# A change to a kernel

A Trainium2 kernel in raw Bass. Each change is traced through the code before it is run; then its result is given, and at the end why.

## The inputs

From the reference program:

~~~python
kernel_name = 'mk_cond_seq_d2_seqx_r4_4821d2'
~~~

The reference program's inputs, by name, type and shape:

~~~text
x: float32 [8, 512, 256]
cond_256: float32 [8, 64]
L0_cond_norm_w: float32 [256, 64]
L0_cond_up_w: float32 [2048, 256]
L0_cond_down_w: float32 [256, 1024]
L1_cond_attn_gamma_w: float32 [256, 64]
L1_cond_attn_beta_w: float32 [256, 64]
L1_cond_W_q: float32 [256, 256]
L1_cond_W_k: float32 [256, 256]
L1_cond_W_v: float32 [256, 256]
L1_cond_W_o: float32 [256, 256]
L1_cond_attn_alpha_w: float32 [256, 64]
L1_cond_ffn_gamma_w: float32 [256, 64]
L1_cond_ffn_beta_w: float32 [256, 64]
L1_cond_gate_w: float32 [1024, 256]
L1_cond_hidden_w: float32 [1024, 256]
L1_cond_out_w: float32 [256, 1024]
L1_cond_out_b: float32 [256]
L1_cond_ffn_alpha_w: float32 [256, 64]
~~~

## The kernel

This version passes the check below. Parts that the changes do not touch are left out, as marked.

~~~python
import concourse.bass as bass
from concourse import mybir
from contextlib import ExitStack
def cond_seq_kernel(nc, x_tok, xT, condT, vec_wT, up_wT, down_wT, wqT, wkT, wvT, woT, gate_wT, hidden_wT,
                    out_wT, out_b, out):
    f32 = mybir.dt.float32
    f32r = mybir.dt.float32r
    bf16 = mybir.dt.bfloat16
    ALU = mybir.AluOpType
    ACT = mybir.ActivationFunctionType
    AX = mybir.AxisListType
    P = 128
    B = condT.shape[1]
    C = condT.shape[0]
    D = vec_wT.shape[2]
    KD = D // P
    S = xT.shape[0] * P // B
    T = S // P
    FF = down_wT.shape[0]
    KF = FF // P
    NH = gate_wT.shape[1] // P
    HD = 16
    G = 4
    J = 4
    W = 512
    EPS = 1e-6
    ROUND = 1.5 * 2.0 ** 23
    QMAX = 127.0
    PARTS = ((0, 0), (0, 1), (1, 0))
    ROWS = 3 * HD
# ... lines 31 to 38 stand in the diff
            return nc.dram_tensor(name, shape, f32, kind="Internal").ap()
        x1_dram = dram("x1_spill", (B, T, P, D))
        xa_dram = dram("xa_spill", (B, T, P, KD, P))
        alpha_dram = dram("alpha_spill", (B, 3 * D))
        single = [ctx.enter_context(nc.psum_tensor(f"bank{i}", [P, W], f32)) for i in range(6)]
        raw_pair = ctx.enter_context(nc.psum_tensor("raw_pair", [P, 2, W], f32))
        psum = [s[:] for s in single] + [raw_pair[:, half, :] for half in range(2)]
        par = sb(ctx, "par", [P, B, 5 * KD])
        SCALE0, AGAM, ABET, FGAM, FBET = (KD * n for n in range(5))
        ident = sb(ctx, "ident", [P, P])
        identb = sb(ctx, "identb", [P, P], bf16)
        minus_half = sb(ctx, "minus_half", [P, T])
        wdeq = sb(ctx, "wdeq", [P, 1])
        gate_w = [sb(ctx, f"gate_w{i}", [P, KD, NH * P], f32r) for i in range(2)]
        hidden_w = [sb(ctx, f"hidden_w{i}", [P, KD, NH * P], f32r) for i in range(2)]
        out_w = [sb(ctx, f"out_w{i}", [P, NH, D], f32r) for i in range(2)]
        wq = [sb(ctx, f"wq{i}", [P, KD, D], f32r) for i in range(2)]
        wk = [sb(ctx, f"wk{i}", [P, KD, D], f32r) for i in range(2)]
        wv = [sb(ctx, f"wv{i}", [P, KD, D], f32r) for i in range(2)]
# ... lines 58 to 79 stand in the diff
        wscale = sb(phase1, "wscale", [P, 1])
        small_loaded = sem("small_loaded")
        down_loaded = sem("down_loaded")
        weight_loaded = [sem(f"weight_loaded{i}") for i in range(7)]
        ostage_zeroed = sem("ostage_zeroed")
# ... lines 85 to 88 left out
        par_ready = sem("par_ready")
        wdeq_ready = sem("wdeq_ready")
        high_done = sem("high_done")
        vectors_done = sem("vectors_done")
        alpha_done = sem("alpha_done")
        alpha_stored = sem("alpha_stored")
        down_steps = sem("down_steps")
        mean_summed = sem("mean_summed")
        late = [(q_st, wq, wqT), (k_st, wk, wkT), (v_st, wv, wvT), (o_st, wo, woT),
                (hidden_st, hidden_w, hidden_wT), (out_st, out_w, out_wT), (gate_st, gate_w, gate_wT)]
        WO = 3
        CHUNKS = [slice(FF, FF + W), slice(0, W), slice(FF + W, FF + 2 * W), slice(W, 2 * W)]
# ... lines 101 to 112 left out
        gelu_done = sem("gelu_done")
        h_done = sem("h_done")
        scale_steps = sem("scale_steps")
        dequant_done = sem("dequant_done")
# ... lines 117 to 119 left out
        qT_copied = sem("qT_copied")
        down_done = sem("down_done")
        x1_done = sem("x1_done")
        x1_stored = [sem(f"x1_stored{t}") for t in range(T)]
# ... lines 124 to 128 left out
        xa_done = sem("xa_done")
        xa_stored = [sem(f"xa_stored{s}") for s in range(2)]
# ... lines 131 to 136 left out
        ones_ready = sem("ones_ready")
        stack_ones = sem("stack_ones")
# ... lines 139 to 143 left out
        pair_free = [sem("bank_a_free"), sem("bank_b_free")]
# ... lines 145 to 178 left out
        def credited(s, value):
            return value + CREDIT1.get(s, CREDIT2.get(s, 0))
        def live(tile, lag):
            return tile is None or 0 <= tile - lag < B * T
# ... lines 183 to 192 left out
        h = sb(phase1, "h", [P, FF])
        amax = sb(phase1, "amax", [P, 4])
        dequant = sb(phase1, "dequant", [P, 2])
        h_rounded = sb(phase1, "h_rounded", [P, FF])
        h_q = sb(phase1, "h_q", [P, 2, FF], bf16)
        qT = sb(phase1, "qT", [P, FF], bf16)
# ... lines 199 to 201 left out
        ms2 = sb(phase1, "ms2", [P, 1])
        rstd2 = sb(phase1, "rstd2", [P, 1])
        xn = sb(phase1, "xn", [P, D])
        xa = sb(phase1, "xa", [P, 2, KD, P])
        gate_bank = psum[0:2]
# ... lines 207 to 213 stand in the diff
        def load_tile(sp, b, t, tile):
            if live(tile, 0):
                b, t, n = back(b, t, 0)
                sp.wait_ge(x1_done, credited(x1_done, n - 3))
                sp.dma_start(xt[:, t, :], x_tok[b, t * P:(t + 1) * P, :]).then_inc(xt_loaded[t], 16)
                sp.wait_ge(x_scaled, credited(x_scaled, n - 1))
                sp.dma_start(xk[:, t % 2, :, :], xT[n, :, :, :]).then_inc(xk_loaded[t % 2], 16)
        def act_tile(act, b0, t0, tile):
            def act_gelu(j):
# ... lines 223 to 225 left out
                act.wait_ge(h_done, credited(h_done, 2 * n + j - 1))
                nc.scalar.activation(gelu[:, j, :], gate_bank[j][:], ACT.Gelu, scale=rstd[:, t % 2:t % 2 + 1]) \
                    .then_inc(gelu_done, 1)
            if live(tile, UP):
                act_gelu(0)
            if live(tile, 0):
# ... lines 232 to 235 left out
                for k in range(KD):
                    last = nc.scalar.activation(xs[:, k, :], xk[:, t % 2, k, :], ACT.Copy,
                                                scale=cur_scale[:, k:k + 1])
                last.then_inc(x_scaled, 1)
# ... lines 240 to 245 left out
            if live(tile, DOWN):
# ... lines 247 to 249 left out
                nc.scalar.activation(qT[:], tr_bank[:, 0:FF], ACT.Copy).then_inc(qT_copied, 1)
            if live(tile, NORM):
                b, t, m = back(b0, t0, NORM)
                act.wait_ge(x1_done, credited(x1_done, m + 1))
                act.wait_ge(ms2_done, credited(ms2_done, m))
                act.dma_start(x1_dram[b, t, :, :], x1t[:, t, :]).then_inc(x1_stored[t], 16)
                nc.scalar.activation(square_junk2[:], x1t[:, t, :], ACT.Square, accum_out=ss2[:]) \
                    .then_inc(square2_done, 1)
            if live(tile, STORE):
                b, t, m = back(b0, t0, STORE)
                act.wait_ge(xa_done, credited(xa_done, m + 1))
                act.dma_start(xa_dram[b, t, :, :, :], xa[:, t % 2, :, :]).then_inc(xa_stored[t % 2], 16)
        def pool_tile(pool, b0, t0, tile):
            if live(tile, 0):
# ... lines 264 to 266 left out
                nc.gpsimd.tensor_tensor(xs_part[1][:, t % 2, :, :], xs[:], xs_part[0][:, t % 2, :, :].bitcast(f32),
                                        ALU.subtract).then_inc(x_split, 1)
                pool.wait_ge(gelu_done, credited(gelu_done, 2 * n - 2))
                pool.wait_ge(h_done, credited(h_done, 2 * n - 2))
# ... lines 271 to 273 left out
            if live(tile, NORM):
                b, t, m = back(b0, t0, NORM)
                if tile is None or m > 0:
# ... lines 277 to 279 left out
        def pe_tile(pe, b0, t0, tile):
            def up(j, bank, col, free, full):
# ... lines 282 to 284 left out
                for i, (a, m, k) in enumerate(steps):
                    last = nc.tensor.matmul(bank[j][:], xs_part[a][:, t % 2, k, :],
                                            up_w[m][:, k, col + j * W:col + (j + 1) * W],
                                            start=(i == 0), stop=(i == len(steps) - 1))
                last.then_inc(full, 1)
            def up_gate(j):
                up(j, gate_bank, FF, gelu_done, up_gate_done)
            def up_value(j):
                up(j, val_bank, 0, h_done, up_val_done)
            if live(tile, UP):
                pe.wait_ge(x_split, credited(x_split, back(b0, t0, UP)[2] + 1))
                up_gate(0)
                up_value(0)
                up_gate(1)
            if live(tile, STORE):
# ... lines 300 to 307 stand in the diff
                pe.wait_ge(quantised, credited(quantised, m + 1))
                pe.wait_ge(qT_copied, credited(qT_copied, m))
                for k in range(KF):
                    last = nc.tensor.transpose(tr_bank[:, k * P:(k + 1) * P], h_q[:, t % 2, k * P:(k + 1) * P],
                                               identb[:])
                last.then_inc(q_transposed, 1)
# ... lines 314 to 316 left out
            if live(tile, DOWN):
                b, t, m = back(b0, t0, DOWN)
                pe.wait_ge(qT_copied, credited(qT_copied, m + 1))
                if tile == DOWN:
                    pe.wait_ge(down_steps, 6)
                pe.wait_ge(x1_done, credited(x1_done, m))
                for k in range(KF):
                    last = nc.tensor.matmul(down_bank[:, 0:D], qT[:, k * P:(k + 1) * P], down_q[:, k, :],
                                            start=(k == 0), stop=(k == KF - 1))
                last.then_inc(down_done, 1)
        def dve_tile(dve, b0, t0, tile):
# ... lines 328 to 339 left out
            def gate(j):
                b, t, n = back(b0, t0, UP)
                dve.wait_ge(up_val_done, 2 * n + j + 1)
                dve.wait_ge(gelu_done, credited(gelu_done, 2 * n + j + 1))
                nc.vector.scalar_tensor_tensor(h[:, j * W:(j + 1) * W], val_bank[j][:],
                                               rstd[:, t % 2:t % 2 + 1], gelu[:, j, :], ALU.mult, ALU.mult) \
                    .then_inc(h_done, 1)
# ... lines 347 to 349 left out
                gate(1)
            if live(tile, STORE):
                b, t, m = back(b0, t0, STORE)
                dve.wait_ge(xn_transposed, credited(xn_transposed, m + 1))
# ... lines 354 to 360 stand in the diff
            if live(tile, UP):
                b, t, n = back(b0, t0, UP)
                dve.wait_ge(h_done, credited(h_done, 2 * n + 2))
                nc.vector.tensor_reduce(amax[:, 0:1], h[:], AX.X, ALU.max, apply_absolute_value=True) \
# ... lines 365 to 383 left out
            if live(tile, NORM):
# ... lines 385 to 387 left out
                nc.vector.tensor_scalar(xn[:], x1t[:, t, :], rstd2[:], None, ALU.mult).then_inc(xn_done, 1)
# ... lines 389 to 394 left out
            if live(tile, DOWN):
# ... lines 396 to 398 left out
                if tile is None or m >= T:
                    dve.wait_ge(x1_stored[t], credited(x1_stored[t], b * 16))
                nc.vector.scalar_tensor_tensor(x1t[:, t, :], down_bank[:, 0:D], dequant[:, t % 2:t % 2 + 1],
                                               xt[:, t, :], ALU.mult, ALU.add).then_inc(x1_done, 1)
        def load_up_sp(sp):
            src = up_wT.rearrange("(k p) n -> p k n", p=P)
            for i, cols in enumerate(CHUNKS):
                sp.dma_start(up_st[:, :, cols], src[:, :, cols]).then_inc(up_loaded[i], 16)
        def load_down_sp(sp):
            sp.dma_start(down_st[:], down_wT.rearrange("(k p) n -> p k n", p=P)).then_inc(down_loaded, 16)
        def store_alphas_sp(sp):
            sp.wait_ge(alpha_done, 3)
            sp.dma_start(alpha_dram, alpha_sb[:].rearrange("b a n -> b (a n)")).then_inc(alpha_stored, 16)
        def load_late_sp(sp, numbers):
            for n in numbers:
                dst, _, src = late[n]
                if n != WO:
                    sp.dma_start(dst[:], src.rearrange("(k p) n -> p k n", p=P)).then_inc(weight_loaded[n], 16)
                    continue
                sp.wait_ge(ostage_zeroed, 1)
                wo_rows = woT.rearrange("(g j d) n -> j d g n", g=G, j=J)
                for j in range(J):
                    sp.dma_start(o_st[32 * j:32 * j + HD, :, :], wo_rows[j]).then_inc(weight_loaded[n], 16)
        def load_small_act(act):
            act.dma_start(cond_sb[:], condT).then_inc(small_loaded, 16)
            act.dma_start(vec_w[:], vec_wT).then_inc(small_loaded, 16)
            act.dma_start(outb_sb[:], out_b.partition_broadcast(B)).then_inc(small_loaded, 16)
        def up_high_act(act):
            for i, cols in enumerate(CHUNKS):
                act.wait_ge(up_loaded[i], 16)
                nc.scalar.activation(up_w[0][:, :, cols], up_st[:, :, cols], ACT.Copy).then_inc(up_high, 1)
        def late_high_act(act, numbers):
            for n in numbers:
                src, dst, _ = late[n]
                act.wait_ge(weight_loaded[n], 64 if n == WO else 16)
                nc.scalar.activation(dst[0][:], src[:], ACT.Copy).then_inc(high_done, 1)
        def load_xa_sp(sp, c):
            sp.dma_start(x_in[:], xa_dram[c].rearrange("t p k n -> p t k n")).then_inc(xa_loaded, 16)
        def split_xa_act(act, c, v_use=None):
            act.wait_ge(xa_loaded, (c + 1) * 16)
            if v_use is not None:
                for m in range(2):
                    act.wait_ge(pair_free[m], credited(pair_free[m], v_use + 1))
            nc.scalar.activation(xa_part[0][:].rearrange("p k (t n) -> p t k n", t=T), x_in[:], ACT.Copy) \
                .then_inc(q_in_high, 1)
        def split_xa_pool(pool, c):
            pool.wait_ge(q_in_high, c + 1)
# ... lines 446 to 455 stand in the diff
            nc.gpsimd.memset(ones[:], 1.0).then_inc(consts_ready, 1)
            nc.gpsimd.memset(ident[:], 0.0).then_inc(consts_ready, 1)
            nc.gpsimd.memset(identb[:], 0.0).then_inc(consts_ready, 1)
            nc.gpsimd.memset(minus_half[:], -0.5).then_inc(consts_ready, 1)
            pool.wait_ge(consts_ready, 4)
            for m in (ident, identb):
                nc.gpsimd.affine_select(out=m[:], in_=m[:], compare_op=ALU.not_equal, fill=1.0, base=0,
                                        pattern=[[-1, P]], channel_multiplier=1).then_inc(consts_ready, 1)
            nc.gpsimd.memset(o_st[:], 0.0).then_inc(ostage_zeroed, 1)
        def vectors_pe(pe):
            pe.wait_ge(small_loaded, 16 * 3)
            for v in range(5):
                for k in range(KD):
                    last = nc.tensor.matmul(psum[7][:, (v * KD + k) * B:(v * KD + k + 1) * B],
                                            vec_w[:, v, k * P:(k + 1) * P], cond_sb[:], start=True, stop=True)
            last.then_inc(vectors_done, 1)
            for v in range(2):
                last = nc.tensor.matmul(psum[6][0:B, v * D:(v + 1) * D], cond_sb[:], vec_w[:, 5 + v, :],
                                        start=True, stop=True)
            last.then_inc(vectors_done, 1)
        def mean_pe(pe):
            pe.wait_ge(consts_ready, 6)
            pe.wait_ge(down_steps, 1)
            nc.tensor.matmul(psum[5][:, 0:1], ones[:], absum[:], start=True, stop=True).then_inc(mean_summed, 1)
        def vectors_dve(dve):
            dve.wait_ge(vectors_done, 1)
            vectors = psum[7][:, 0:5 * KD * B].rearrange("p (v b) -> p b v", b=B)
            nc.vector.tensor_scalar(par[:, :, 0:KD], vectors[:, :, 0:KD], 1.0, None, ALU.add).then_inc(par_ready, 1)
            nc.vector.tensor_copy(par[:, :, KD:], vectors[:, :, KD:]).then_inc(par_ready, 1)
        def alphas_dve(dve):
            dve.wait_ge(vectors_done, 2)
            dve.wait_ge(small_loaded, 16 * 3)
            nc.vector.tensor_copy(alpha_sb[:, 0:2, :], psum[6][0:B, :].rearrange("b (a n) -> b a n", a=2)) \
                .then_inc(alpha_done, 1)
            dve.wait_ge(alpha_done, 1)
            nc.vector.tensor_tensor(alpha_sb[:, 2, :], alpha_sb[:, 1, :], outb_sb[:], ALU.mult) \
                .then_inc(alpha_done, 2)
        def up_low_dve(dve):
            for i, cols in enumerate(CHUNKS):
                dve.wait_ge(up_high, i + 1)
                nc.vector.tensor_tensor(up_w[1][:, :, cols], up_st[:, :, cols], up_w[0][:, :, cols].bitcast(f32),
                                        ALU.subtract).then_inc(up_low, 1)
        def down_mean_dve(dve):
            dve.wait_ge(down_loaded, 16)
            nc.vector.tensor_reduce(absum[:], down_st[:], AX.XY, ALU.add, apply_absolute_value=True) \
                .then_inc(down_steps, 1)
            dve.wait_ge(mean_summed, 1)
            nc.vector.tensor_scalar(mean[:], psum[5][:, 0:1], 1.0 / (FF * D), 1e-5, ALU.mult, ALU.max) \
                .then_inc(down_steps, 1)
            dve.wait_ge(down_steps, 2)
            nc.vector.tensor_scalar(wdeq[:], mean[:], 1.0 / QMAX, None, ALU.mult).then_inc(wdeq_ready, 1)
            nc.vector.reciprocal(wscale[:], mean[:]).then_inc(down_steps, 1)
            dve.wait_ge(wdeq_ready, 1)
        def down_quantised_dve(dve):
            dve.wait_ge(down_steps, 3)
            nc.vector.tensor_scalar(down_st[:], down_st[:], wscale[:], 1.0, ALU.mult, ALU.min) \
                .then_inc(down_steps, 1)
            dve.wait_ge(down_steps, 4)
            nc.vector.tensor_scalar(down_st[:], down_st[:], -1.0, ROUND, ALU.max, ALU.add) \
# ... lines 515 to 533 stand in the diff
            elif n == 2:
                load_down_sp(sp)
                load_late_sp(sp, (0, 1, 2, 3))
            elif n == 3:
                store_alphas_sp(sp)
# ... lines 539 to 571 stand in the diff
                vectors_dve(dve)
                dve.wait_ge(par_ready, 2)
            elif n == 1:
                down_mean_dve(dve)
# ... lines 576 to 617 stand in the diff
        ss3 = sb(ctx, "ss3", [P, T])
# ... lines 619 to 625 stand in the diff
        o_bank = psum[5]
        SOFTMAX_SCALE = HD ** -0.5
        HALF = T // 2
        RAWS = 2 * T
        AHEAD = RAWS + 3
        HALVES = 2 * G * T
        SHIFTS = 8 * 16
        STACK = 12 * 16
        RESERVED = NH - 2
        def staging(m, w):
            if m == 0:
# ... lines 637 to 658 stand in the diff
            eng.dma_start((q_stack, k_stack)[w][64 * half + HD * r:64 * half + HD * (r + 1), G * m:G * m + G, :]
                          .bitcast(f32), staging(m, w)[part][64 * half:64 * half + 64, :].bitcast(f32)) \
                .then_inc(stacked[m], 16)
        def stack_sp(sp, m, uses, scores=None, x1_of=None):
            for w, rows in ((0, range(ROWS // HD)), (1, range(ROWS // HD - 2))):
                if w == 1 and x1_of is not None:
                    sp_x1(sp, x1_of, 1)
                sp.wait_ge(pair_free[w], credited(pair_free[w], uses[w] + 1))
                if scores is not None:
                    sp.wait_ge(score_full, scores)
                for half in range(2):
                    for r in rows:
                        stack_dma(sp, m, w, half, r)
        def stack_act(act, m, half, use, scores=None):
            act.wait_ge(pair_free[1], credited(pair_free[1], use + 1))
            if scores is not None:
                act.wait_ge(score_full, scores)
            for r in range(ROWS // HD - 2, ROWS // HD):
                stack_dma(act, m, 1, half, r)
        def v_pe(pe, c, m, use):
            pe.wait_ge(q_in_low, credited(q_in_low, c + 1))
            pe.wait_ge(pair_free[m], credited(pair_free[m], use))
            for t in range(HALF):
                tok = (m * HALF + t) * P
                for i, (a, wp, k) in enumerate(PROJECTION):
                    last = nc.tensor.matmul(ab[m][:, t * D:(t + 1) * D], xa_part[a][:, k, tok:tok + P],
                                            wv[wp][:, k, :], start=(i == 0), stop=(i == 5))
            last.then_inc(pair_full[m], 1)
        def v_dve(dve, c, m, use):
            dve.wait_ge(pv_done, credited(pv_done, c * 16))
            dve.wait_ge(pair_full[m], use + 1)
            nc.vector.tensor_scalar(v_ext[:, m * HALF:(m + 1) * HALF, :, 0:HD],
                                    ab[m][:].rearrange("p (t h d) -> p t h d", t=HALF, d=HD), 1.0, None, ALU.mult) \
                .then_inc(pair_free[m], 1)
        def raw_at(b, n):
            return b + n // (RAWS * G), n % (RAWS * G) // RAWS, n % RAWS
        def raw_pe(pe, b, g, e, half):
            slot, qt = 2 * g + e // T, e % T
            if half == 1:
                if e == 0 and g % 2 == 0:
                    pe.wait_ge(stacked[g // 2], (b + 1) * STACK)
                pe.wait_ge(raw_read, credited(raw_read, b * (RAWS * G) + (RAWS * g + e)))
            rows = slice(64 * half, 64 * half + ROWS)
            mm = nc.tensor.matmul(raw_pair[:, half, :], q_stack[rows, slot, qt * P:(qt + 1) * P],
                                  k_stack[rows, slot, :], start=True, stop=True)
            if half == 0:
                mm.then_inc(raw_full, 1)
        def maximum_dve(dve, b, g, e):
            dve.wait_ge(raw_full, b * (RAWS * G) + (RAWS * g + e + 1))
            nc.vector.reduce_max(rowmax[:, e:e + RAWS + 1:RAWS], raw_pair[:], AX.X).then_inc(raw_read, 1)
        def shift_dve(dve, b, g):
            n = J * T
            dve.wait_ge(raw_read, credited(raw_read, b * (RAWS * G) + RAWS * (g + 1)))
            nc.vector.tensor_scalar(shift[:, 0:n], rowmax[:], -1.0, None, ALU.mult).then_inc(shift_high, 1)
            dve.wait_ge(shift_high, b * G + (g + 1))
            nc.vector.scalar_tensor_tensor(shift[:, n:2 * n], rowmax[:], -1.0, shift[:, 0:n].bitcast(f32), ALU.mult,
                                           ALU.subtract).then_inc(shift_low, 1)
            dve.wait_ge(shift_low, b * G + (g + 1))
            dve.wait_ge(shift_loaded, credited(shift_loaded, (b * G + g) * SHIFTS))
            nc.vector.transpose(shift_rows[:], shift[:].bitcast(f32)).then_inc(shift_turned, 1)
        def shift_sp(sp, b, g):
            sp.wait_ge(shift_turned, b * G + (g + 1))
            for part in range(2):
                row = ROWS + part
                dst = q_stack[row:row + 65:64, 2 * g:2 * g + 2, :].rearrange("h s (q i r) -> h s q i r", q=T, r=32)
                for i in range(P // 32):
                    first = 32 * i + J * T * part
                    sp.dma_start(dst[:, :, :, i, :].bitcast(f32), shift_rows[first:first + J * T, :]) \
                        .then_inc(shift_loaded, 16)
        def score_pe(pe, b, g, kt, j):
            half, slot = j % 2, 2 * g + j // 2
            c = 16 * g + J * kt + j
            pe.wait_ge(exp_done, credited(exp_done, b * 64 + (c - 2 if c >= 3 else 0)))
            if kt == 0 and j == 0:
                pe.wait_ge(shift_loaded, credited(shift_loaded, (b * G + (g + 1)) * SHIFTS))
            rows = slice(64 * half, 64 * half + SROWS)
            nc.tensor.matmul(score_bank[c % 3][:], k_stack[rows, slot, kt * P:(kt + 1) * P], q_stack[rows, slot, :],
                             start=True, stop=True).then_inc(score_full, 1)
        def exp_act(act, b, g, kt, j):
# ... lines 738 to 741 left out
            nc.scalar.activation(probs[:, (kt % 2) * J + j, :], score_bank[c % 3][:], ACT.Exp).then_inc(exp_done, 1)
        def values_pe(pe, b, g, kt, v_use=None):
            if v_use is not None:
                m = kt // HALF
                pe.wait_ge(pair_free[m], credited(pair_free[m], v_use + 1))
            pe.wait_ge(exp_done, credited(exp_done, b * 64 + (16 * g + J * (kt + 1))))
            if kt == 0:
                pe.wait_ge(o_read, credited(o_read, b * G + g))
            for j in range(J):
                last = nc.tensor.matmul(o_bank[32 * j:32 * j + HD + 1, :], v_ext[:, kt, J * g + j, :],
                                        probs[:, (kt % 2) * J + j, :], start=(kt == 0), stop=(kt == T - 1))
            last.then_inc(pv_done, 1)
# ... lines 754 to 760 left out
        def divide_dve(dve, b, g):
            blocks = o_tok[:].rearrange("p (q d) -> p q d", d=32)
            dve.wait_ge(o_read, credited(o_read, b * G + (g + 1)))
            nc.vector.reciprocal(inv_sum[:], blocks[:, :, HD:HD + 1]).then_inc(norm_steps, 1)
            dve.wait_ge(norm_steps, b * (2 * G) + (2 * g + 1))
            nc.vector.tensor_tensor(blocks, blocks, inv_sum[:].broadcast_to([P, S // 32, 32]), ALU.mult) \
                .then_inc(norm_steps, 1)
        def turn_dve(dve, b, g):
            dve.wait_ge(norm_steps, b * (2 * G) + (2 * g + 2))
            dve.wait_ge(on_low, credited(on_low, b * G + g))
            nc.vector.transpose(o_sb[:], o_tok[:]).then_inc(on_done, 1)
        def normalise_act(act, b, g, staged, wo_use=None):
            act.wait_ge(on_done, b * G + (g + 1))
            if wo_use is not None:
                act.wait_ge(pair_free[1], credited(pair_free[1], wo_use + 1))
            if g == 2:
                act.wait_ge(stacked[0], staged * STACK)
            nc.scalar.activation(split[:, g, :], o_sb[:], ACT.Copy).then_inc(on_high, 1)
        def normalise_pool(pool, b, g):
            pool.wait_ge(on_high, b * G + (g + 1))
# ... lines 781 to 788 left out
        def wo_pe(pe, c, t, use):
            m = t // HALF
            if t == 0:
                pe.wait_ge(on_low, credited(on_low, c * G + G))
            if t % HALF == 0:
                pe.wait_ge(pair_free[m], credited(pair_free[m], use))
            steps = [(a, wp, g) for g in range(G) for a, wp in PARTS]
            for i, (a, wp, g) in enumerate(steps):
                last = nc.tensor.matmul(ab[m][:, (t % HALF) * D:(t % HALF + 1) * D],
# ... lines 798 to 813 left out
        def squares_act(act, c, m):
            act.wait_ge(x2_done[m], credited(x2_done[m], c + 1))
            for t in range(m * HALF, (m + 1) * HALF):
                last = nc.scalar.activation(scratch[m][:, (t % HALF) * D:(t % HALF + 1) * D], x2[:, t, :], ACT.Square,
# ... lines 818 to 825 left out
        def normed_dve(dve, c, splits):
            dve.wait_ge(rstd3_done, c + 1)
            dve.wait_ge(q_in_low, credited(q_in_low, splits))
            for t in range(T):
                last = nc.vector.tensor_scalar(xn3[:, t, :], x2[:, t, :], rstd3[:, t:t + 1], None, ALU.mult)
# ... lines 831 to 836 left out
        def xf_pe(pe, c, use):
            pe.wait_ge(xn3_done, c + 1)
            for k in reversed(range(KD)):
                pe.wait_ge(pair_free[k], credited(pair_free[k], use[k]))
                for t in range(T):
                    last = nc.tensor.transpose(ab[k][:, t * P:(t + 1) * P], xn3[:, t, k * P:(k + 1) * P], ident[:])
# ... lines 843 to 861 left out
        def hidden_pe(pe, c, n, f, use):
            pe.wait_ge(f_in_low, credited(f_in_low, KD * (c + 1)))
            pe.wait_ge(pair_free[n], credited(pair_free[n], use + f))
            weight = (gate_w, hidden_w)[n]
            for i, (a, wp, k) in enumerate(PROJECTION):
                last = nc.tensor.matmul(ab[n][:], weight[wp][:, k, f * P:(f + 1) * P], xf_part[a][:, k, :],
# ... lines 868 to 893 left out
        def out_pe(pe, c, t, half, use):
# ... lines 895 to 900 left out
            for i in range(half * n, half * n + n):
                a, wp, f = steps[i]
                last = nc.tensor.matmul(ab[m][:, (t % HALF) * D:(t % HALF + 1) * D], hid[a][:, f, t * P:(t + 1) * P],
# ... lines 904 to 995 left out
        def act_batch(act, b, u, ffn, following):
            table, at = plan(ffn, following), uses(ffn, following)[0]
            staged = b + 2 if following else b + 1
# ... lines 999 to 1113 left out
        def sp_batch(sp, b, u, ffn, following):
# ... lines 1115 to 1117 left out
            if following:
# ... lines 1119 to 1121 left out
                load_xa_sp(sp, b + 1)
            if ffn:
                sp_x1(sp, b - 1, 0)
            stack_sp(sp, 1, both(u, at["qk1"]), None, b - 1 if ffn else None)
# ... lines 1126 to 1129 left out
            if following:
                stack_sp(sp, 0, both(u, at["qk0"]), b * 64 + 32)
            shift_sp(sp, b, 3)
            if following:
                shift_sp(sp, b + 1, 0)
            if ffn:
# ... lines 1136 to 1145 stand in the diff
                sp_x1(sp, B - 1, m)
            sp_falpha(sp, B - 1)
            sp_store(sp, B - 1)
# ... lines 1149 to 1160 stand in the diff
                squares_act(act, B - 1, m)
            xf_act(act, B - 1, (END + 1, END + 1))
            for f in range(NH):
# ... lines 1164 to 1170 stand in the diff
            rstd_pool(pool, B - 1)
            xf_pool(pool, B - 1)
            bias_pool(pool, B - 1)
            for f in range(NH):
                product_pool(pool, B - 1, f)
# ... lines 1176 to 1186 stand in the diff
                wo_pe(pe, B - 1, t, END)
            xf_pe(pe, B - 1, (END + 1, END + 1))
            for f in range(NH):
                for n in range(2):
                    hidden_pe(pe, B - 1, n, f, END + 2)
            for pieces in OUT_PIECES:
# ... lines 1193 to 1208 stand in the diff
                wo_dve(dve, B - 1, m, END)
                x2_dve(dve, B - 1, m, END)
            mean_dve(dve, B - 1)
            normed_dve(dve, B - 1, B)
            xf_dve(dve, B - 1, (END + 1, END + 1))
            for f in range(NH):
                gate_dve(dve, B - 1, f)
                product_dve(dve, B - 1, f, END + 2)
            for m in range(2):
                out_dve(dve, B - 1, m, END + 2 + NH)
        def phase2_program(eng, before, batch, after):
            before(eng)
            batch(eng, 0, BEFORE, False, True)
            with eng.Fori(0, B - 2) as i:
                batch(eng, i + 1, i * USES_LOOP + (BEFORE + USES_FIRST), True, True)
            batch(eng, B - 1, BEFORE + USES_FIRST + (B - 2) * USES_LOOP, True, False)
            after(eng)
        with nc.Block() as block:
            @block.sync
            def _(sp):
                phase2_program(sp, sp_before, sp_batch, sp_after)
            @block.scalar
            def _(act):
                phase2_program(act, act_before, act_batch, act_after)
            @block.gpsimd
            def _(pool):
                phase2_program(pool, pool_before, pool_batch, pool_after)
            @block.tensor
            def _(pe):
                phase2_program(pe, pe_before, pe_batch, pe_after)
            @block.vector
            def _(dve):
                phase2_program(dve, dve_before, dve_batch, dve_after)
# ... lines 1242 to 1272 left out
~~~

## The check

Each version is built for the chip and then run in the instruction-level simulator with its race detector on. The run must end, and the outputs must be finite and agree with the reference within bounds. A version can fail by a data race, a semaphore race, a deadlock, NaN or inf, wrong values, a read of memory that it has not written, or a refusal by the build. The simulator fills memory that was never written with NaN and refuses most reads of bytes that still belong to an earlier tile.

## Change 1, to the kernel above

~~~diff
--- before.py
+++ after.py
@@ -31,8 +31,8 @@
     SROWS = ROWS + 2
     ctx = ExitStack()
     with ctx:
-        def sb(stack, name, shape, dt=f32):
-            return stack.enter_context(nc.sbuf_tensor(name, shape, dt))
+        def sb(stack, name, shape, dt=f32, side="left"):
+            return stack.enter_context(nc.sbuf_tensor(name, shape, dt, side=side))
         def sem(name):
             return ctx.enter_context(nc.semaphore(name))
         def dram(name, shape):
@@ -58,22 +58,30 @@
         wo = [sb(ctx, f"wo{i}", [P, G, D], f32r) for i in range(2)]
         x_in = sb(ctx, "x_in", [P, T, KD, P])
         xa_part = [sb(ctx, f"xa_part{i}", [P, KD, S], f32r) for i in range(2)]
+        staged = ExitStack()
+        up_st = sb(staged, "up_st", [P, KD, 2 * FF], side="right")
+        down_st = sb(staged, "down_st", [P, KF, D], side="right")
+        vec_w = sb(staged, "vec_w", [C, 7, D], side="right")
+        alpha_sb = sb(staged, "alpha_sb", [B, 3, D], side="right")
+        outb_sb = sb(staged, "outb_sb", [B, D], side="right")
+        q_st = sb(staged, "q_st", [P, KD, D], side="right")
+        k_st = sb(staged, "k_st", [P, KD, D], side="right")
+        v_st = sb(staged, "v_st", [P, KD, D], side="right")
+        o_st = sb(staged, "o_st", [P, G, D], side="right")
+        staged.close()
+        q_stack = sb(ctx, "q_stack", [P, 2 * G, S], f32r, side="right")
+        k_stack = sb(ctx, "k_stack", [P, 2 * G, S], f32r, side="right")
+        split = sb(ctx, "split", [P, 8, S], f32r, side="right")
+        rowmax = sb(ctx, "rowmax", [P, J * T])
+        shift = sb(ctx, "shift", [P, 2 * J * T], f32r)
+        shift_rows = sb(ctx, "shift_rows", [P, 2 * J * T])
         phase1 = ExitStack()
         up_w = [sb(phase1, f"up_w{i}", [P, KD, 2 * FF], f32r) for i in range(2)]
         down_q = sb(phase1, "down_q", [P, KF, D], bf16)
-        up_st = sb(phase1, "up_st", [P, KD, 2 * FF])
-        down_st = sb(phase1, "down_st", [P, KF, D])
         gate_st = down_st[:].rearrange("p (k a) n -> p k (a n)", k=KD)
         hidden_st = up_st[:, 0, :].rearrange("p (k n) -> p k n", k=KD)
         out_st = up_st[:, 1, :].rearrange("p (k n) -> p k n", k=NH)
-        q_st = sb(phase1, "q_st", [P, KD, D])
-        k_st = sb(phase1, "k_st", [P, KD, D])
-        v_st = sb(phase1, "v_st", [P, KD, D])
-        o_st = sb(phase1, "o_st", [P, G, D])
         cond_sb = sb(phase1, "cond_sb", [C, B])
-        vec_w = sb(phase1, "vec_w", [C, 7, D])
-        outb_sb = sb(phase1, "outb_sb", [B, D])
-        alpha_sb = sb(phase1, "alpha_sb", [B, 3, D])
         ones = sb(phase1, "ones", [P, P])
         absum = sb(phase1, "absum", [P, 1])
         mean = sb(phase1, "mean", [P, 1])
@@ -207,7 +215,8 @@
         val_bank = psum[2:4]
         tr_bank = psum[4][:].bitcast(bf16)
         down_bank = psum[5]
-        xn_bank = psum[6]
+        def normed_bank(tile):
+            return psum[0] if tile is not None and tile > B * T else psum[6]
         UP, DOWN, NORM, STORE = 1, 2, 3, 4
         def back(b, t, lag):
             return b + (t - lag) // T, (t - lag) % T, b * T + (t - lag)
@@ -300,8 +309,11 @@
                 b, t, m = back(b0, t0, STORE)
                 pe.wait_ge(xn_done, m + 1)
                 pe.wait_ge(xa_done, credited(xa_done, m))
+                bank = normed_bank(tile)
+                if tile is not None and tile > B * T:
+                    pe.wait_ge(gelu_done, credited(gelu_done, 2 * B * T))
                 for k in range(KD):
-                    last = nc.tensor.transpose(xn_bank[:, k * P:(k + 1) * P], xn[:, k * P:(k + 1) * P], ident[:])
+                    last = nc.tensor.transpose(bank[:, k * P:(k + 1) * P], xn[:, k * P:(k + 1) * P], ident[:])
                 last.then_inc(xn_transposed, 1)
             if live(tile, DOWN):
                 b, t, m = back(b0, t0, DOWN)
@@ -354,7 +366,7 @@
                 if tile is None or m >= 2:
                     dve.wait_ge(xa_stored[t % 2], credited(xa_stored[t % 2], (b * 2 + t // 2) * 16))
                 for k in range(KD):
-                    last = nc.vector.tensor_scalar(xa[:, t % 2, k, :], xn_bank[:, k * P:(k + 1) * P],
+                    last = nc.vector.tensor_scalar(xa[:, t % 2, k, :], normed_bank(tile)[:, k * P:(k + 1) * P],
                                                    par[:, b, AGAM + k:AGAM + k + 1],
                                                    par[:, b, ABET + k:ABET + k + 1], ALU.mult, ALU.add)
                 last.then_inc(xa_done, 1)
@@ -446,10 +458,13 @@
             nc.gpsimd.tensor_tensor(xa_part[1][:].rearrange("p k (t n) -> p t k n", t=T), x_in[:],
                                     xa_part[0][:].rearrange("p k (t n) -> p t k n", t=T).bitcast(f32),
                                     ALU.subtract).then_inc(q_in_low, 1)
-        def late_low(eng, ops, n):
+        def late_low(pool, n, part=0, parts=1):
             src, dst, _ = late[n]
-            eng.wait_ge(high_done, n + 1)
-            ops.tensor_tensor(dst[1][:], src[:], dst[0][:].bitcast(f32), ALU.subtract)
+            rows = src.shape[1] // parts
+            rows = slice(part * rows, (part + 1) * rows)
+            pool.wait_ge(high_done, n + 1)
+            return nc.gpsimd.tensor_tensor(dst[1][:, rows, :], src[:, rows, :], dst[0][:, rows, :].bitcast(f32),
+                                           ALU.subtract)
         def constants_pool(pool):
             for s, value in list(CREDIT1.items()) + list(CREDIT2.items()):
                 nc.gpsimd.sem_inc(s, value)
@@ -515,19 +530,25 @@
                 .then_inc(down_steps, 1)
             dve.wait_ge(down_steps, 5)
             nc.vector.tensor_scalar(down_q[:], down_st[:], ROUND, None, ALU.subtract).then_inc(down_steps, 1)
-        def phase1_program(eng, tile_step, before, between=lambda eng: None):
-            for t in range(T):
-                before(eng, t)
-                tile_step(eng, 0, t, t)
-            between(eng)
-            with eng.Fori(1, B) as b:
+        LAST = (B - 1) * T
+        PEELED = 3
+        def phase1_program(eng, tile_step, before):
+            for n in range(PEELED * T):
+                before(eng, n)
+                tile_step(eng, n // T, n % T, n)
+            with eng.Fori(PEELED, B - 1) as b:
                 for t in range(T):
                     tile_step(eng, b, t, None)
-            for t in range(STORE):
-                before(eng, T + t)
-                tile_step(eng, B, t, B * T + t)
-        SPLITS = {2: (0, 1, 2), 3: (3, 4), T: (5, 6)}
-        LATE_ON_DVE = {T + 3: (5, 6)}
+            for n in range(LAST, B * T + STORE):
+                before(eng, n)
+                tile_step(eng, n // T, n % T, n)
+        SPLITS = {2: (0, 1, 2), 3: (3, 4), T + 1: (5,), T + 2: (6,)}
+        LATE_HALVES = {T + 1: ((5, 0),), T + 2: ((5, 1),), T + 3: ((6, 0), (6, 1))}
+        SPLIT_AT, QK_AT, STACK_AT, RAWS_AT = 2 * T + 1, (LAST, LAST + 2), B * T, B * T + 1
+        RAW_STEPS = (3, 4, 4)
+        def raws_before(n):
+            first = sum(RAW_STEPS[:n - RAWS_AT])
+            return range(first, first + RAW_STEPS[n - RAWS_AT]) if n >= RAWS_AT else ()
         def before_sp(sp, n):
             if n == 0:
                 load_up_sp(sp)
@@ -539,33 +560,60 @@
                 sp.wait_ge(up_low, len(CHUNKS))
                 load_late_sp(sp, (4, 5))
             elif n == T:
+                sp.wait_ge(down_steps, 6)
+                load_late_sp(sp, (6,))
+            elif n == 2 * T:
                 for s in range(2):
                     sp.wait_ge(xa_stored[s], credited(xa_stored[s], 2 * 16))
                 load_xa_sp(sp, 0)
-        def between_sp(sp):
-            sp.wait_ge(down_steps, 6)
-            load_late_sp(sp, (6,))
+            elif n == STACK_AT:
+                sp.wait_ge(stack_ones, 2)
+                stack_sp(sp, 0, (0, 0))
         def before_act(act, n):
             if n == 0:
                 load_small_act(act)
                 up_high_act(act)
             late_high_act(act, SPLITS.get(n, ()))
-            if n == T + 2:
+            if n == SPLIT_AT:
                 split_xa_act(act, 0)
+            for w in range(2):
+                if n == QK_AT[w] + 1:
+                    act.wait_ge(alpha_stored, 16)
+                    qk_act(act, 0, w, 0, psum[7])
+            if n == STACK_AT:
+                act.wait_ge(stack_ones, 2)
+                for half in range(2):
+                    stack_act(act, 0, half, 0)
         def before_pool(pool, n):
             if n == 0:
                 constants_pool(pool)
             for m in SPLITS.get(n, ()):
                 if n < T:
-                    late_low(pool, nc.gpsimd, m)
-            if n == T + 3:
+                    late_low(pool, m)
+            for m, part in LATE_HALVES.get(n, ()):
+                late_low(pool, m, part, 2)
+            if n == SPLIT_AT:
                 split_xa_pool(pool, 0)
+            elif n == LAST:
+                for half in range(2):
+                    nc.gpsimd.memset(k_stack[:, G * half:G * (half + 1), :].bitcast(f32), 1.0).then_inc(stack_ones, 1)
         def before_pe(pe, n):
             if n == 0:
                 vectors_pe(pe)
             elif n == 1:
                 mean_pe(pe)
                 pe.wait_ge(up_low, len(CHUNKS))
+            for w in range(2):
+                if n == QK_AT[w]:
+                    pe.wait_ge(par_ready, 2)
+                    if w == 1:
+                        pe.wait_ge(pair_free[0], credited(pair_free[0], 1))
+                    qk_pe(pe, 0, 0, w, 0, psum[7])
+            if n == RAWS_AT:
+                pe.wait_ge(xa_done, credited(xa_done, RAWS_AT - STORE))
+            for e in raws_before(n):
+                for half in (1, 0):
+                    raw_pe(pe, *raw_at(0, e), half)
         def before_dve(dve, n):
             if n == 0:
                 up_low_dve(dve)
@@ -576,42 +624,22 @@
                 alphas_dve(dve)
             elif n == 2:
                 down_quantised_dve(dve)
-            for m in LATE_ON_DVE.get(n, ()):
-                late_low(dve, nc.vector, m)
-        with nc.Block() as block:
-            @block.sync
-            def _(sp):
-                phase1_program(sp, load_tile, before_sp, between_sp)
-                sp.wait_ge(alpha_stored, 16)
-            @block.scalar
-            def _(act):
-                phase1_program(act, act_tile, before_act)
-                for t in range(T):
-                    act.wait_ge(x1_stored[t], credited(x1_stored[t], B * 16))
-                for s in range(2):
-                    act.wait_ge(xa_stored[s], credited(xa_stored[s], B * T // 2 * 16))
-            @block.gpsimd
-            def _(pool):
-                phase1_program(pool, pool_tile, before_pool)
-            @block.tensor
-            def _(pe):
-                phase1_program(pe, pe_tile, before_pe)
-            @block.vector
-            def _(dve):
-                phase1_program(dve, dve_tile, before_dve)
+            for w in range(2):
+                if n == QK_AT[w] + 1:
+                    qk_dve(dve, 0, w, 0, psum[7])
+            for e in raws_before(n):
+                b, g, r = raw_at(0, e)
+                maximum_dve(dve, b, g, r)
+                if r == RAWS - 1:
+                    shift_dve(dve, b, g)
         phase1.close()
-        q_stack = sb(ctx, "q_stack", [P, 2 * G, S], f32r)
-        k_stack = sb(ctx, "k_stack", [P, 2 * G, S], f32r)
+        hid = [sb(ctx, f"hid{i}", [P, NH, S], f32r) for i in range(2)]
         v_ext = sb(ctx, "v_ext", [P, T, G * J, HD + 1])
         probs = sb(ctx, "probs", [P, 2 * J, S])
         aalpha = sb(ctx, "aalpha", [P, D])
         falpha = sb(ctx, "falpha", [P, 2, D])
         xf_part = [sb(ctx, f"xf_part{i}", [P, KD, S], f32r) for i in range(2)]
-        split = sb(ctx, "split", [P, 8, S], f32r)
         x2 = sb(ctx, "x2", [P, T, D])
-        rowmax = sb(ctx, "rowmax", [P, J * T])
-        shift = sb(ctx, "shift", [P, 2 * J * T], f32r)
-        shift_rows = sb(ctx, "shift_rows", [P, 2 * J * T])
         o_sb = sb(ctx, "o_sb", [P, S])
         o_tok = sb(ctx, "o_tok", [P, S])
         inv_sum = sb(ctx, "inv_sum", [P, S // 32, 1])
@@ -619,7 +647,6 @@
         ms3 = sb(ctx, "ms3", [P, T])
         rstd3 = sb(ctx, "rstd3", [P, T])
         scratch = [sb(ctx, f"scratch{i}", [P, W]) for i in range(2)]
-        hid = [sb(ctx, f"hid{i}", [P, NH, S], f32r) for i in range(2)]
         xn3 = x_in[:].rearrange("p t k n -> p t (k n)")
         score_bank = psum[0:3]
         ab = psum[3:5]
@@ -637,22 +664,25 @@
                 return split[:, 2 + w, :], split[:, 6 + w, :]
             return hid[0][:, RESERVED + w, :], hid[1][:, RESERVED + w, :]
         PROJECTION = [(a, m, k) for k in range(KD) for a, m in PARTS]
-        def qk_pe(pe, c, m, w, use):
+        def qk_pe(pe, c, m, w, use, bank=None):
+            bank = ab[w] if bank is None else bank
             pe.wait_ge(q_in_low, credited(q_in_low, c + 1))
             pe.wait_ge(pair_free[w], credited(pair_free[w], use))
             weight = (wq, wk)[w]
             for i, (a, wp, k) in enumerate(PROJECTION):
-                last = nc.tensor.matmul(ab[w][:], weight[wp][:, k, m * P:(m + 1) * P], xa_part[a][:, k, :],
+                last = nc.tensor.matmul(bank[:], weight[wp][:, k, m * P:(m + 1) * P], xa_part[a][:, k, :],
                                         start=(i == 0), stop=(i == 5))
             last.then_inc(pair_full[w], 1)
-        def qk_act(act, m, w, use):
+        def qk_act(act, m, w, use, bank=None):
+            bank = ab[w] if bank is None else bank
             act.wait_ge(pair_full[w], use + 1)
-            nc.scalar.activation(staging(m, w)[0], ab[w][:], ACT.Copy, scale=SOFTMAX_SCALE if w == 0 else 1.0) \
+            nc.scalar.activation(staging(m, w)[0], bank[:], ACT.Copy, scale=SOFTMAX_SCALE if w == 0 else 1.0) \
                 .then_inc(qk_high, 1)
-        def qk_dve(dve, m, w, n):
+        def qk_dve(dve, m, w, n, bank=None):
+            bank = ab[w] if bank is None else bank
             dve.wait_ge(qk_high, n + w + 1)
             high, low = staging(m, w)
-            nc.vector.scalar_tensor_tensor(low, ab[w][:], SOFTMAX_SCALE if w == 0 else 1.0, high.bitcast(f32),
+            nc.vector.scalar_tensor_tensor(low, bank[:], SOFTMAX_SCALE if w == 0 else 1.0, high.bitcast(f32),
                                            ALU.mult, ALU.subtract).then_inc(pair_free[w], 1)
         def stack_dma(eng, m, w, half, r):
             part = ((0, 0, 1), (0, 1, 0))[w][r]
@@ -1136,10 +1166,13 @@
                 sp_store(sp, b - 1)
         END = BEFORE + USES_FIRST + (B - 2) * USES_LOOP + uses(True, False)[1]
         def sp_before(sp):
-            sp.wait_ge(ones_ready, 2)
-            sp.wait_ge(stack_ones, 1)
-            stack_sp(sp, 0, (0, 0))
+            phase1_program(sp, load_tile, before_sp)
+            sp.wait_ge(alpha_stored, 16)
             shift_sp(sp, 0, 0)
+            for t in range(T):
+                sp.wait_ge(x1_stored[t], credited(x1_stored[t], B * 16))
+            for s in range(2):
+                sp.wait_ge(xa_stored[s], credited(xa_stored[s], B * T // 2 * 16))
         def sp_after(sp):
             sp_aalpha(sp, B - 1)
             for m in range(2):
@@ -1149,12 +1182,7 @@
             for m in range(2):
                 sp.wait_ge(y_stored[m], credited(y_stored[m], B * 16))
         def act_before(act):
-            for w in range(2):
-                qk_act(act, 0, w, 0)
-            act.wait_ge(ones_ready, 2)
-            act.wait_ge(stack_ones, 1)
-            for half in range(2):
-                stack_act(act, 0, half, 0)
+            phase1_program(act, act_tile, before_act)
         def act_after(act):
             normalise_act(act, B - 1, G - 1, B)
             for m in range(2):
@@ -1164,7 +1192,8 @@
                 gate_act(act, B - 1, f, END + 2)
                 product_act(act, B - 1, f, END + 2, B)
         def pool_before(pool):
-            nc.gpsimd.memset(k_stack[:, G:2 * G, :].bitcast(f32), 1.0).then_inc(ones_ready, 1)
+            phase1_program(pool, pool_tile, before_pool)
+            pool.wait_ge(x1_done, credited(x1_done, B * T))
             nc.gpsimd.memset(v_ext[:, :, :, HD:HD + 1], 1.0).then_inc(ones_ready, 1)
         def pool_after(pool):
             normalise_pool(pool, B - 1, G - 1)
@@ -1176,11 +1205,11 @@
             for m in range(2):
                 out_pool(pool, B - 1, m, END + 2 + NH)
         def pe_before(pe):
-            for w in range(2):
-                qk_pe(pe, 0, 0, w, 0)
-            for n in range(AHEAD):
-                for half in (1, 0):
-                    raw_pe(pe, *raw_at(0, n), half)
+            phase1_program(pe, pe_tile, before_pe)
+            pe.wait_ge(gelu_done, credited(gelu_done, 2 * B * T))
+            pe.wait_ge(h_done, credited(h_done, 2 * B * T))
+            pe.wait_ge(qT_copied, credited(qT_copied, B * T))
+            pe.wait_ge(xa_done, credited(xa_done, B * T))
         def pe_after(pe):
             values_pe(pe, B - 1, G - 1, T - 1)
             for t in range(T):
@@ -1193,16 +1222,9 @@
                 for t, half in pieces:
                     out_pe(pe, B - 1, t, half, END + 2 + NH)
         def dve_before(dve):
-            nc.vector.memset(k_stack[:, 0:G, :].bitcast(f32), 1.0).then_inc(stack_ones, 1)
+            phase1_program(dve, dve_tile, before_dve)
             nc.vector.memset(o_bank[:], 0.0)
-            dve.wait_ge(ones_ready, 2)
-            for w in range(2):
-                qk_dve(dve, 0, w, 0)
-            for n in range(AHEAD):
-                b, g, e = raw_at(0, n)
-                maximum_dve(dve, b, g, e)
-                if e == RAWS - 1:
-                    shift_dve(dve, b, g)
+            dve.wait_ge(ones_ready, 1)
         def dve_after(dve):
             normalise_dve(dve, B - 1, G - 1)
             for m in range(2):
~~~

### Trace

1. The hunks, in order.
- `sb` gains `side`.
- Staging tiles `up_st` to `o_st` go to the right side in `staged`, which closes. `q_stack`, `k_stack`, `split` then take those bytes; `rowmax`, `shift`, `shift_rows` move ahead of phase 1.
- `xn_bank` becomes `normed_bank(tile)`: bank 6, or bank 0 for tiles above `B * T`.
- `late_low` runs on Pool only, for weights 5 and 6 in halves.
- `phase1_program` peels three batches and the last one; `before_*` gain QK, stacking and raw scores.
- The first Block and its barrier go; `hid` moves ahead of `v_ext`.
- `qk_*` take an optional bank (`psum[7]`).
- `*_before` call `phase1_program` and gain tail waits. `ones_ready` is now 1, `stack_ones` 2.

2. Shapes. J*G*HD gives D=256, so KD=2. Two W halves give FF=1024, KF=8. `gate_st` needs 8*256 = 2*NH*128, so NH=8. `HALF*D` = 512 gives T=4 and S=512.

3. Right-side bytes per partition, measured down from the top: `up_st` 0-16K, `down_st` 16-24K, `vec_w` 24-31K, `alpha_sb` 31-34K, `outb_sb` 34-35K, `q_st` 35-37K, `k_st` 37-39K, `v_st` 39-41K, `o_st` 41-45K. After closing: `q_stack` 0-16K, `k_stack` 16-32K, `split` 32-48K. Thus `k_stack` slots 0..3 (depth 24-32K) cover all of `vec_w` and the upper 1 KiB of `alpha_sb`, row `alpha_sb[:, 2, :]`.

4. Space. Phase 2 holds the same tiles as before, so its sum does not grow. The printed phase-1 tiles come to about 183 KiB with the 48 KiB on the right, but several tiles are left out, so a total cannot be formed. Nothing printed exceeds the limit of about 208 KiB.

5. Does bank 6 stay safe between `normed_bank` and raw scores? Tile B*T still uses bank 6 for m=B*T-4. At B*T+1, PE waits `xa_done` for B*T-3, exactly that tile's read. Later transposes use bank 0 after `gelu_done` 2*B*T, so ScalarE has read the gate bank. Each later transpose waits `xa_done` m. Closed.

6. Bank 7: `qk_pe` w=0 at LAST waits `par_ready` 2, so the vectors have been read. w=1 at LAST+2 waits `pair_free[0]` 1, given by `qk_dve` at LAST+1. The first raw into half 1 waits `stacked[0]`, whose DMAs follow `pair_free[1]`. That wait closes bank 7.

7. Is there a deadlock? PE does QK0 at LAST, ACT and DVE consume it at LAST+1; QK1 at LAST+2 is consumed at LAST+3; SP and ACT stack at LAST+4. PE raws start at LAST+5 with counts 3+4+4=11=AHEAD, and DVE handles the same numbers before the same tile. Raw 7 completes group 0 in the last tile and `shift_dve` follows. SP reaches `shift_sp` after its program and waits `shift_turned`. No cycle appears in the printed waits.

8. Late weights: SP loads 4 and 5 at n=3, and 6 at T after `down_steps` 6. ACT rounds 5 at T+1 and 6 at T+2. Pool takes 5 in rows 0:4 and 4:8, then 6 in rows 0:1 and 1:2, after `high_done` 6 and 7. `dst` has the same middle dimension, so every row is written.

9. xa input: batch 0 stores finish at tile 7; SP loads at 8 after both `xa_stored` reach 32. DVE's waits admit a slot's next store only after its previous one landed, so a mixed count cannot satisfy this. ACT and Pool split at 9, before QK.

10. Does `q_stack` overwrite live `up_st`? Stack DMAs wait `stack_ones` 2, which Pool gives after its last `late_low`; those followed ACT's `high_done`. DVE's `up_low` reads precede the late loads. Nothing live remains there.

11. `split`: `staging(0, w)` uses slots 2+w and 6+w. Slot 7 is depth 32-34K, `alpha_sb` rows 0 and 1. ACT runs `act.wait_ge(alpha_stored, 16)` before `qk_act`, and DVE's write waits `qk_high`. That orders the alpha store's read before `split` is written.

12. The same question for `k_stack`: who orders the alpha DMA before Pool's memset? The reader is `sp.dma_start(alpha_dram, alpha_sb...).then_inc(alpha_stored, 16)` at n=3. The writer is `nc.gpsimd.memset(k_stack[:, G * half:...], 1.0)` at n=LAST, half 0, covering row 2's 1 KiB on all partitions, including 0..B-1. Printed waits on `alpha_stored` are ACT's at LAST+1 and LAST+3 and SP's after its program. ACT's come after Pool's memset point and signal nothing back to it; SP's comes later still.

13. Could another wait imply it? Pool's printed waits ahead of that memset, beside the one on its own `consts_ready`, are on `gelu_done`, `h_done`, `high_done`, `q_in_high`. Those lead back to x loads and weight loads, separate DMAs with their own semaphores. The DMA page of the Trainium skill says completion is not FIFO per issuing engine and that only the full count of 16 means a transfer finished. SP's later loads therefore do not prove the alpha store has read its source. The removed Block used to end with SP's `alpha_stored` wait and a barrier before any `k_stack` write. Some Pool lines of the tile step are left out; they are unchanged and predate this need. The pair is unordered in the printed code, though far apart in time.

14. Left-side reuse without the barrier: `v_ext` lies over `down_q`; Pool waits `x1_done` B*T. `probs` is written after scores, behind `shift_loaded` and therefore DVE's last tile. `hid` staging follows PE's last up matmul. `o_bank` memset follows DVE's own last read of bank 5 through DVE's last `xn_transposed` wait, which PE signals behind `xn_done` B*T, an increment later than that read. These close.

15. Weighing: the one gap is Pool's `k_stack` memset against the alpha store's read of `alpha_sb[:, 2, :]`. It is a missing order, not a likely wrong value, so it would surface as a data race. It rests on right-side tiles being packed downward without gaps and on the detector treating DMAs of one queue as unordered. The forecast is a data race, with moderate confidence.

Verdict before the run: it fails with a data race (chance of passing: 43 in 100).

### Result

The version passed the check. It also gave the right result on a Trainium2 chip.

## Why change 1 passed

A near version failed with a data race:

~~~text
PsumBankConflict: PSUM bank conflict (core 0): PE WRITE(bank5) and the earlier DVE READ(bank5) both use PSUM bank 5, partitions 0-31, and nothing orders them: the earlier instruction is DVE instruction #55 and engine PE is only synchronized with DVE instructions through #53.
[cut]
~~~

From that version to this one (the hunks that bear on the fault; 7 others are left out):

~~~diff
--- before.py
+++ after.py
@@ -216,5 +216,6 @@
         tr_bank = psum[4][:].bitcast(bf16)
         down_bank = psum[5]
-        xn_bank = psum[5][:, D:2 * D]
+        def normed_bank(tile):
+            return psum[0] if tile is not None and tile > B * T else psum[6]
         UP, DOWN, NORM, STORE = 1, 2, 3, 4
         def back(b, t, lag):
@@ -309,6 +310,9 @@
                 pe.wait_ge(xn_done, m + 1)
                 pe.wait_ge(xa_done, credited(xa_done, m))
+                bank = normed_bank(tile)
+                if tile is not None and tile > B * T:
+                    pe.wait_ge(gelu_done, credited(gelu_done, 2 * B * T))
                 for k in range(KD):
-                    last = nc.tensor.transpose(xn_bank[:, k * P:(k + 1) * P], xn[:, k * P:(k + 1) * P], ident[:])
+                    last = nc.tensor.transpose(bank[:, k * P:(k + 1) * P], xn[:, k * P:(k + 1) * P], ident[:])
                 last.then_inc(xn_transposed, 1)
             if live(tile, DOWN):
@@ -363,5 +367,5 @@
                     dve.wait_ge(xa_stored[t % 2], credited(xa_stored[t % 2], (b * 2 + t // 2) * 16))
                 for k in range(KD):
-                    last = nc.vector.tensor_scalar(xa[:, t % 2, k, :], xn_bank[:, k * P:(k + 1) * P],
+                    last = nc.vector.tensor_scalar(xa[:, t % 2, k, :], normed_bank(tile)[:, k * P:(k + 1) * P],
                                                    par[:, b, AGAM + k:AGAM + k + 1],
                                                    par[:, b, ABET + k:ABET + k + 1], ALU.mult, ALU.add)
@@ -600,9 +604,12 @@
                 mean_pe(pe)
                 pe.wait_ge(up_low, len(CHUNKS))
-            elif n == QK_AT:
-                pe.wait_ge(par_ready, 2)
-                pe.wait_ge(alpha_done, 3)
-                for w in range(2):
-                    qk_pe(pe, 0, 0, w, 0, psum[6 + w])
+            for w in range(2):
+                if n == QK_AT[w]:
+                    pe.wait_ge(par_ready, 2)
+                    if w == 1:
+                        pe.wait_ge(pair_free[0], credited(pair_free[0], 1))
+                    qk_pe(pe, 0, 0, w, 0, psum[7])
+            if n == RAWS_AT:
+                pe.wait_ge(xa_done, credited(xa_done, RAWS_AT - STORE))
             for e in raws_before(n):
                 for half in (1, 0):
@@ -1203,4 +1210,5 @@
             pe.wait_ge(h_done, credited(h_done, 2 * B * T))
             pe.wait_ge(qT_copied, credited(qT_copied, B * T))
+            pe.wait_ge(xa_done, credited(xa_done, B * T))
         def pe_after(pe):
             values_pe(pe, B - 1, G - 1, T - 1)
~~~

The new version holds because the bank that receives the transposed `xn` is no longer the down projection's bank. The decisive rule is in both the message and the Trainium skill's PSUM page: PE and DVE accesses to one bank and quadrant must be ordered even when their columns differ.

The near version had `xn_bank = psum[5][:, D:2 * D]` beside `down_bank = psum[5]`. Its message reports a PE write to bank 5 against DVE read #55, with PE synchronized only through #53, and names no operands. The likely pair is the transpose and DVE's previous-tile read of `down_bank`. The transpose waits `xn_done` and the older `xa_done`, but in `dve_tile` the `xn` write precedes that read. A second exposed pair is the down matmul, which waits `x1_done` m, against the same tile's `xa` read.

`normed_bank` removes both pairs by using bank 6, then bank 0 above `B * T`. The reuse is closed by waits:
- `gelu_done` at `2 * B * T` precedes each bank 0 transpose.
- `xa_done` at `RAWS_AT - STORE` covers the last bank 6 read before raw scores use bank 6.
- `xa_done` at `B * T` in `pe_before` covers the bank 0 reads before scores use bank 0.

The near run shows that sharing bank 5 under its waits fails; removing each wait was not run.

The trace in hindsight. Step 13 went wrong, and step 15 ranked its result first. It asked whether another wait implied the alpha store's completion, and dismissed SP's later loads with "not FIFO per issuing engine". That warning concerns a later DMA on fewer engines.

The same page of the Trainium skill says each engine's semaphore increment lands only after every earlier write from that engine. `load_xa_sp(sp, 0)` is issued on SP after `store_alphas_sp`. Both its sides have 128 partitions as the slowest dimension, so it uses all 16 engines. A full `xa_loaded` therefore implies the alpha store has finished.

ACT waits `xa_loaded`, then increments `q_in_high`. Pool waits that in `split_xa_pool` at `2 * T + 1`, before the `k_stack` memset at `LAST`, which is at least `3 * T`. The ordering was on the page. How the checker models it is not printed; the run only shows no report.

The overlap computed in steps 3 and 12 recounts correctly under downward packing. Step 5 closed the bank 6 reuse soundly, but step 14 did not name the final `xa_done` wait that protects bank 0 for scores. Step 14 also inferred DVE's last tile from `shift_loaded`, which is false: `before_dve` runs `shift_dve` before that tile's step. The same `xa_done` wait at `B * T` is what puts the scores behind DVE's last `xa` write; ScalarE's own `xa_done` wait in its last STORE step already puts `probs` behind it.

To carry over. When a barrier is removed and a buffer that an SP-issued DMA reads is reused, check whether a later SP DMA that uses all 16 engines is waited on in full along the chain to the new writer. When a PSUM tile moves, check every PE and DVE pair by whole bank, including the bank's next user.
